# A change to a kernel

A Trainium2 kernel in raw Bass. Each change is traced through the code before it is run; then its result is given, and at the end why.

## The inputs

From the reference program:

~~~python
kernel_name = 'mk_vit_tower_postln_d4_tok_img256_r4_822c09'
~~~

The reference program's inputs, by name, type and shape:

~~~text
x: float32 [16, 3, 96, 96]
L0_tok_W: float32 [64, 768]
L0_tok_b: float32 [64]
L0_attn_ln_w: float32 [64]
L0_attn_ln_b: float32 [64]
L0_attn_Wu: float32 [64, 128]
L0_attn_bu: float32 [128]
L0_attn_Wv: float32 [64, 128]
L0_attn_bv: float32 [128]
L0_attn_Wbase: float32 [64, 128]
L0_attn_bbase: float32 [128]
L0_attn_q_w: float32 [1, 128]
L0_attn_q_b: float32 [1, 128]
L0_attn_k_w: float32 [1, 128]
L0_attn_k_b: float32 [1, 128]
L0_attn_w_rel: float32 [2047]
L0_attn_Wo: float32 [128, 64]
L0_attn_bo: float32 [64]
L0_ffn_gate_w: float32 [64, 8]
L0_ffn_gate_b: float32 [8]
L0_ffn_w1: float32 [8, 64, 256]
L0_ffn_b1: float32 [8, 256]
L0_ffn_w2: float32 [8, 256, 64]
L0_ffn_b2: float32 [8, 64]
L1_attn_nu_log: float32 [64]
L1_attn_theta_log: float32 [64]
L1_attn_gamma_log: float32 [64]
L1_attn_B_re: float32 [64, 64]
L1_attn_B_im: float32 [64, 64]
L1_attn_C_re: float32 [64, 64]
L1_attn_C_im: float32 [64, 64]
L1_ffn_router_w: float32 [8, 64]
L1_ffn_w1: float32 [8, 64, 64]
L1_ffn_b1: float32 [8, 64]
L1_ffn_w2: float32 [8, 64, 64]
L1_ffn_b2: float32 [8, 64]
L2_attn_Wq: float32 [64, 64]
L2_attn_Wk: float32 [64, 64]
L2_attn_Wv: float32 [64, 64]
L2_attn_Wo: float32 [64, 64]
L2_ffn_gamma: float32 [64]
L2_ffn_beta: float32 [64]
L2_ffn_Wr: float32 [64, 8]
L2_ffn_br: float32 [8]
L2_ffn_W1: float32 [8, 64, 128]
L2_ffn_b1: float32 [8, 128]
L2_ffn_W2: float32 [8, 128, 64]
L2_ffn_b2: float32 [8, 64]
L3_attn_W: float32 [64, 64]
L3_ffn_W1: float32 [64, 256]
L3_ffn_b1: float32 [256]
L3_ffn_Wg: float32 [256, 8]
L3_ffn_bg: float32 [8]
L3_ffn_Wd: float32 [8, 256, 64]
L3_ffn_bd: float32 [8, 64]
~~~

## The kernel

This version passes the check below. Parts that the changes do not touch are left out, as marked.

~~~python
from contextlib import ExitStack
import numpy as np
import concourse.bass as bass
from concourse import mybir
ALU = mybir.AluOpType
ACT = mybir.ActivationFunctionType
AX = mybir.AxisListType.X
F32 = mybir.dt.float32
BF16 = mybir.dt.bfloat16
I16, I32 = mybir.dt.int16, mybir.dt.int32
P = 128
IMAGES, SIDE, PATCH, CHANNELS = 16, 96, 16, 3
POS = (SIDE // PATCH) ** 2
TOK = IMAGES * POS
D = 64
HALF = TOK // 2
TT, NT = 96, HALF // 96
PER = IMAGES // 2
IN_K = CHANNELS * PATCH * PATCH // P
E = 8
CAP = -(-5 * TOK // (4 * E))
MPE = 1024
HEADS, DH, TOP = 4, 16, 8
SPAD = 40
QT = 5
LAST, HALF_KEYS = QT - 1, POS // 2
SCORE_UNITS = [(j, g) for j in (0, 1) for g in range(j + 1)] + [(LAST, s) for s in range(3)] \
    + [(j, g) for j in (2, 3) for g in range(j + 1)]
FT = 5
NEG = -1.0e30
EPS = 1e-5
FMAX = 3.4028234e38
PI = float(np.pi)
WIDTHS = [
# ... lines 35 to 48 left out
OFF = {}
# ... lines 50 to 53 left out
WCOLS = _at
GROUPS = {"tok": ("tok_w", "gamma_log"), "a0": ("bu", "bo_row"), "f0": ("gate_w", "w1_0"), "f0b": ("w2_0", "w2_0"),
          "cen": ("lru_c1", "b2_2"), "r1": ("lru_b1", "w1_1"), "r2": ("wq2", "w1_2"), "r3": ("W3", "Wd")}
CONST_WIDTHS = [("ident", P), ("ident2", P), ("centre", P), ("mean", 2), ("rope_c", POS), ("rope_s", POS), ("sign", 1),
                ("first", E), ("slot_id", E)]
COFF = {}
# ... lines 60 to 63 left out
CCOLS = _at
BCONST_WIDTHS = [("ones_tri", 2 * TT), ("ident", P), ("id2", D), ("selk", (QT + 1) * P), ("slot_base", 2 * NT * E)]
BOFF = {}
# ... lines 67 to 70 left out
BCOLS = _at
SEL1, SEL2 = 2 * E * P, E * P
SLOT_STEP = 1024
SAT = 3.3895313892515355e38
LIMIT_A = 2.0 ** -64
LIMIT_B = 0.5 * (1 + 2.0 ** -20) * 2.0 ** 64 / SAT
SEMS = """tok_w const bconst sels maskk patch0 patch1 patch2 patch3 patch4 patch5
w_a0 w_f0 w_f0b w_cen w_r1 w_r2 w_r3
zero3 rows_c wo_c cen_c wr_gam wr_bet_mm wr_bet rows_zero still topped replaced filled idrep
iota0 rows0 x0_t x0_ready slot slot_b slot_in disp x0_parts xd_done xd_in z0 h0_dve h0_act ys_done ys_in
put gate0 gate0_b gate0_in back
acc sq xc var sd rs bc hp xn
dve_step act_step pool_step
lru_exp lru_ang lru_sin lru_tab
proj_base proj_base_sw proj_v proj_u silu_base silu_v silu_u rope_tab rope_in q_ready k_ready qk_done kern_ready ctx_done uc_ready
logits exp_in exp_out onehot counted comb_split comb_turned comb_t ctf_ready gates z_done act_out gated y_done
guarded
lru_u lru_w
k_done q_done v2_done q_hi q_rest q_mid q_low q_parts k_parts k_bcast v2_ready score_mm score_red late_keys late_keys_in top_in top_out top_sum sub2 exp2_out norm2
prob2 prob2_t prob2_copied ctx2_done ctx2_ready
x3_done x3_ready s3_done h3_t h3_copied exp3_in exp3_out p3_ready p3_t p3_copied0 p3_copied1
h3_ready y3_done comb3_done wd_c logits3_T logits3_in bias3 bias3_c bias3_split hres hres_in tile3 ss
out_act out_dve stored""".split()
def tower(nc, patches, weights, consts, bconsts, sels, maskk, iota, rows0, bias3, scratch, out):
    with ExitStack() as ctx:
        def sb(name, shape, dt=F32):
            return ctx.enter_context(nc.sbuf_tensor(name, shape, dt))
        S = {n: ctx.enter_context(nc.semaphore(n)) for n in SEMS}
        X = sb("patch_sb", [P, IN_K, TOK])
        WT = sb("weights_sb", [P, WCOLS])
        CT = sb("consts_sb", [P, CCOLS])
        BT = sb("bconsts_sb", [P, BCOLS], BF16)
        SL = sb("selectors", [P, SEL1 + SEL2], BF16)
        def w(name, rows=P, r0=0):
            a, b = OFF[name]
            return WT[r0:r0 + rows, a:b]
        def c(name, rows=P, r0=0):
            a, b = COFF[name]
            return CT[r0:r0 + rows, a:b]
        def cb(name, rows=P, r0=0):
            a, b = BOFF[name]
            return BT[r0:r0 + rows, a:b]
        HP = sb("h", [P, HALF])
        XN = sb("xn", [P, HALF])
        XC = sb("centred", [P, HALF])
        SQ = sb("squares", [P, HALF])
        SD = sb("std", [P, 4 * NT])
        WRG, BRC = sb("router2_gamma", [P, 2 * E]), sb("router2_bias", [TT, E])
        RS = sb("rstd", [TT, 4 * NT])
# ... lines 120 to 123 left out
        V = sb("v_sb", [P, 8, P])
        RT = sb("rope_tables", [P, 4, POS])
        QP, QS, KP, KS = (sb(n, [P, TOK]) for n in ("qp", "qs", "kp", "ks"))
        QF, KF = sb("q_rot", [P, TOK]), sb("k_rot", [P, TOK])
        ST, KT = sb("s_biased", [P, 8, POS]), sb("kernel_T", [P, 8, POS])
        UC = sb("u_ctx", [P, TOK])
# ... lines 130 to 138 left out
        CTF = sb("combine_parts_T32", [P, HALF])
        idle_in = sb("idle_operand", [P, 512], BF16)
        RING, GRING = 8, 4
        HR = sb("hidden", [P, RING, 2, HALF])
        HG = sb("hidden_gated", [P, GRING, 2, HALF])
        DT = HR[0:CAP, :, :, :]
        SLOTS = E * CAP
        x_flat = X[:, :, :].rearrange("p k t -> p (k t)")
        x_bf = x_flat.bitcast(BF16)
        DS = [x_bf[0:TT, i * SLOTS:(i + 1) * SLOTS] for i in range(2 * NT)]
        in_x, n_x = NT * SLOTS, 2 * NT * D
        XR = x_flat[0:TT, in_x:in_x + n_x].rearrange("p (i d) -> p i d", d=D)
        XP = [x_bf[0:TT, 2 * (in_x + n_x) + j * n_x:2 * (in_x + n_x) + (j + 1) * n_x].rearrange("p (i d) -> p i d", d=D)
              for j in range(3)]
        IO = sb("slot_iota", [TT, SLOTS], I16)
        BR0 = sb("bias0_row", [P, E * D])
        XK = sb("x0_tok", [TT, 2 * NT, D])
        slot = sb("slot_of_token", [TT, 2 * NT])
        SLB = KP[:, :].rearrange("p (h n) -> p h n", h=2)
        XD = sb("x0_slots", [P, SLOTS // 2])
        HD = [[x[:, 0:4 * CAP] for x in pair] for pair in ((U, B1), (B2, UC))]
        YP, YN = (x[0:CAP, 0:E * D].rearrange("p (s f) -> p s f", s=2) for x in (KS, QP))
        YS = QF[0:CAP, 0:E * D].rearrange("p (e d) -> p e d", d=D)
        PB = QS[:, 0:HALF]
        RY, RX = sb("guard_y", [P, HALF]), sb("limits_y", [P, HALF])
# ... lines 164 to 170 left out
        ua, ub = sb("lru_ua", [P, TOK]), sb("lru_ub", [P, TOK])
        wst = sb("lru_state", [P, TOK])
        WC, WS = sb("lru_wc", [P, TOK]), sb("lru_ws", [P, TOK])
        QA = sb("q_parts12", [P, QT * P], BF16)
        QB = sb("q_part3_sel", [P, (QT + 1) * P], BF16)
        q2b = sb("q2_tmp", [D, QT * P], BF16)
        qres = sb("q_rest", [P, QT * P])
        KB = sb("k_parts_img", [P, POS * D], BF16)
        k1f = sb("k_rest", [TT, NT * P])
        kp3 = sb("k_parts_tok", [TT, 3, NT * P], BF16)
        SC = sb("scores", [P, QT, HEADS, SPAD])
        REP = sb("scores_rest", [P, QT, HEADS, SPAD])
        PR = sb("probs", [P, QT, HEADS, 64])
        top = sb("top8", [P, QT, HEADS, 8])
        X1 = X[:, :, :].rearrange("p k t -> p (k t)")
        SE = X1[:, 0:QT * HEADS * SPAD].rearrange("p (j h s) -> p j h s", j=QT, h=HEADS)
        TE = X1[:, QT * HEADS * SPAD:QT * HEADS * (SPAD + 8)].rearrange("p (j h s) -> p j h s", j=QT, h=HEADS)
        CUT = ((0, 3, 24), (3, QT, SPAD))
        d20 = [sb(f"row_stat{i}", [P, QT * HEADS]) for i in range(2)]
        PT = sb("probs_T", [P, 2, QT * P])
        VB = sb("v_blockdiag", [P, 2, IMAGES, 2 * DH])
        CX = sb("ctx2_sb", [P, HALF])
        XT = sb("x3_T", [P, HALF])
# ... lines 194 to 196 left out
        ET = sb("probs3_T", [POS, 8, P])
        HB = sb("h_by_image", [POS, PER, P])
        HH = HR[:, 0:2, :, :].rearrange("p c h n -> p c (h n)")
        BR = sb("bias3_rows", [65, E * D])
# ... lines 201 to 203 left out
        YM = X[:, :, :].rearrange("p k t -> p (k t)")[:, 0:FT * (E + 1) * D].rearrange("p (i d e) -> p i d e", e=E + 1, d=D)
        def pieces3(q):
            return ((0, D // 2), (D // 2, D)) if q >= FT - 2 else ((0, D),)
        def y3(q, a, b):
            bank = (4, 0, 1, 2, 3)[q] if a == 0 else {FT - 2: G + 1, FT - 1: MB}[q]
            return PS[0:64 if q == 0 else P, bank, 0:(b - a) * E]
        LT = sb("logits3_T", [P, P + 64])
        R = sb("residual", [P, FT, D])
        R2, ss = sb("residual_sq", [P, FT, D]), sb("square_sums", [P, FT])
        O = sb("out_sb", [P, FT, D])
        warm = sb("table_warm", [1, 32])
        PS = ctx.enter_context(nc.psum_tensor("ps", [P, 8, 512], F32))
        ZA, ZB, G, YB, MB = 0, 2, 4, 6, 7
        def two(bank, rows=P, r0=0):
            return PS[r0:r0 + rows, bank:bank + 2, 0:HALF]
        def flat2(bank, n, rows=P):
            return PS[0:rows, bank:bank + 2, :].rearrange("p b f -> p (b f)")[:, 0:n]
        def halves(ap):
            return ap.rearrange("p (h n) -> p h n", h=2)
# ... lines 223 to 228 left out
        psCT = PS[0:8 * E, MB, 128:128 + HALF // 2].bitcast(BF16)
        def cols(t):
            return slice(t * TT, (t + 1) * TT)
        psQ = PS[:, ZB:ZB + 2, 0:320].rearrange("p h (j r) -> p h j r", j=QT)
        def slots(x):
            return x[:, :].rearrange("p (j h r) -> p h j r", j=QT, h=2)
        def key_rows(engine, part, h):
            at = 64 + part * IMAGES + h * PER
            engine.dma_start(KB[at:at + PER, :], kp3[:, part, h * NT * D:(h + 1) * NT * D]).then_inc(S["k_bcast"], 16)
        def strips(x):
            return x.rearrange("p (n t) -> p t n", t=NT)
        def in_strips(x):
            return x.rearrange("p (t n) -> p t n", t=NT)
        def rows(h):
            return slice(h * 64, h * 64 + 64)
        def img(b):
            return (b % 2) * 64, b // 2
        FFN = {1: E // 2, 2: E}
        BASE = {1: 0, 2: E // 2}
        CHUNKS = E // 2 + E
        GATE_AT = {1: [G, ZA, ZB, G], 2: [G, ZA, G, ZB, ZA, G, ZB, ZA]}
        def staged(x):
            return x.rearrange("p (g s f) -> p s g f", g=2, s=2)
# ... lines 252 to 254 left out
        def bias0(s, g, j):
            at = 2 * (4 * g + 2 * s) + j
            return w("b1_0")[:, at:at + 1]
        def token_ids():
            return SLB[0:CAP, :, :].rearrange("p h n -> p (h n)")
        def put_rows(engine, e):
            return engine.tensor_scalar(DT[:, e, :, :].rearrange("p h n -> p (h n)"), token_ids(),
                                        c("slot_id", CAP)[:, e:e + 1], None, ALU.is_equal)
# ... lines 263 to 265 left out
            def load(group, sem):
                a, b = OFF[GROUPS[group][0]][0], OFF[GROUPS[group][1]][1]
                sp.dma_start(WT[:, a:b], weights[:, a:b]).then_inc(S[sem], 16)
# ... lines 269 to 305 left out
        def _(pool):
            steps = [0]
            def link(ins):
                steps[0] += 1
                ins.then_inc(S["pool_step"], 1)
                pool.wait_ge(S["pool_step"], steps[0])
            def split_tokens():
                for h in range(2):
                    at = slice(h * NT, (h + 1) * NT)
                    pool.wait_ge(S["x0_ready"], (h + 1) * NT)
                    link(pool.tensor_copy(XP[0][:, at, :], XK[:, at, :]))
                    link(pool.tensor_tensor(XR[:, at, :], XK[:, at, :], XP[0][:, at, :], ALU.subtract))
                    link(pool.tensor_copy(XP[1][:, at, :], XR[:, at, :]))
                    pool.tensor_tensor(XP[2][:, at, :], XR[:, at, :], XP[1][:, at, :], ALU.subtract)\
                        .then_inc(S["x0_parts"], 1)
            def gates32(n):
                pool.wait_ge(S["comb_t"], n)
                pool.tensor_copy(CTF[0:8 * E, :], CT3[0:8 * E, :]).then_inc(S["ctf_ready"], 1)
# ... lines 324 to 356 left out
                n = min(known, POS - 1 - known)
                cz, sz = ck[:, known:known + 1], sk[:, known:known + 1]
                cj, sj = ck[:, 1:n + 1], sk[:, 1:n + 1]
                new = slice(known + 1, known + n + 1)
                link(pool.tensor_scalar(tt1[:, 0:n], sj, sz, None, ALU.mult))
                link(pool.tensor_scalar(tt2[:, 0:n], sj, cz, None, ALU.mult))
                link(pool.tensor_scalar(ck[:, new], cj, cz, None, ALU.mult))
                link(pool.tensor_scalar(sk[:, new], cj, sz, None, ALU.mult))
                link(pool.tensor_tensor(ck[:, new], ck[:, new], tt1[:, 0:n], ALU.subtract))
                link(pool.tensor_tensor(sk[:, new], sk[:, new], tt2[:, 0:n], ALU.add))
                known += n
            pool.tensor_scalar(Cin[:, :], ck[:, :], par[:, 3:4], None, ALU.mult).then_inc(S["lru_tab"], 1)
            pool.tensor_scalar(Sin[:, :], sk[:, :], par[:, 3:4], c("sign"), ALU.mult, ALU.mult).then_inc(S["lru_tab"], 1)
            pool.tensor_scalar(Cout[:, :], ck[:, :], c("sign"), None, ALU.mult).then_inc(S["lru_tab"], 1)
            pool.tensor_scalar(Sout[:, :], sk[:, :], -1.0, None, ALU.mult).then_inc(S["lru_tab"], 1)
            gates32(1)
            pool.wait_ge(S["bconst"], 16)
            pool.tensor_copy(KB[0:64, :].rearrange("p (s e) -> p s e", s=POS),
                             cb("id2", 64).unsqueeze(1).to_broadcast([64, POS, D])).then_inc(S["idrep"], 1)
            pool.wait_ge(S["idrep"], 1)
            pool.tensor_copy(QB[64:120, :], cb("selk", 56, 64)).then_inc(S["idrep"], 1)
            pool.wait_ge(S["idrep"], 2)
            pool.wait_ge(S["w_r2"], 16)
            pool.tensor_scalar(WRG[:, :], w("Wr"), w("gam2"), None, ALU.mult).then_inc(S["wr_gam"], 1)
            for a, b, keys in CUT:
                pool.wait_ge(S["topped"], b * HEADS)
                pool.tensor_tensor(SE[:, a:b, :, 0:keys].rearrange("p j h s -> p (j h) s"),
                                   SC[:, a:b, :, 0:keys].rearrange("p j h s -> p (j h) s"),
                                   top[:, a:b, :, 0].rearrange("p j h -> p (j h)").unsqueeze(2)
                                   .to_broadcast([P, (b - a) * HEADS, keys]), ALU.subtract).then_inc(S["sub2"], 1)
            pool.wait_ge(S["top_sum"], 1)
# ... lines 388 to 403 left out
        def _(pe):
            mm = pe.matmul
            def idle(n, bank):
                for _ in range(n):
                    mm(PS[:, bank, :], idle_in[:, 0:P], idle_in[:, :], start=True, stop=True)
            def variance(k):
                idle(2, ZA)
                pe.wait_ge(S["sq"], k + 1)
                for t in range(NT):
                    last = mm(psVar[:, 2 * t:2 * t + 2], SQ[:, cols(t)], c("mean"),
                              start=True, stop=True)
                last.then_inc(S["var"], 1)
            def broadcast(dst, at):
                for t in range(NT):
                    for h in range(2):
                        last = mm(dst[rows(h), cols(t)], RS[:, at + 2 * t + h:at + 2 * t + h + 1].to_broadcast([TT, D]),
                                  c("ident", TT)[:, 0:TT], start=True, stop=True)
                last.then_inc(S["bc"], 1)
            def spread(k):
                bank = {1: ZB, 4: MB}.get(k, ZA)
                idle(0 if k in (1, 3, 4) else 3, bank)
                pe.wait_ge(S["rs"], k + 1)
                broadcast(psBC, 0)
                idle(1 if k == 1 else 2, bank)
            def residual(name, stop=False):
                mm(psY, c(name), HP[:, :], start=True, stop=stop, skip_group_check=True)
            def logits(n, src, weight):
                for t in range(NT):
                    last = mm(PS[0:TT, MB, 2 * E * t:2 * E * (t + 1)], src[:, cols(t)], weight, start=True, stop=True)
                last.then_inc(S["logits"], 1)
            def ffn(n, src):
# ... lines 435 to 438 left out
                def up(ch):
                    z = ZA if ch % 2 == 0 else ZB
                    if ch >= 2:
                        pe.wait_ge(S["act_out"], BASE[n] + ch - 1)
                    for h in range(2):
                        last = mm(PS[:, z + h, 0:HALF], w1[rows(h), ch, :], src[rows(h), :], start=True, stop=True)
                    last.then_inc(S["z_done"], 1)
                def gate(g, bank, after=None):
                    if after is not None:
                        pe.wait_ge(S["gated"], BASE[n] + after + 1)
                    for h in range(2):
                        last = mm(PS[:, bank + h, 0:HALF], sel[:, g, h, :], CT3[:, :], start=True, stop=True)
                    last.then_inc(S["gates"], 1)
                def down(ch):
                    pe.wait_ge(S["gated"], BASE[n] + ch + 1)
                    for h in range(2):
                        last = mm(PS[rows(h), YB, 0:HALF], w2[:, ch, :], HG[:, ch % GRING, h, :],
                                  start=False, stop=(ch == chunks - 1), skip_group_check=True)
                    last.then_inc(S["y_done"], 1)
                def bias2(start):
                    pe.wait_ge(S["ctf_ready"], n)
                    mm(psY, w(f"b2_{n}"), CTF[:, :], start=start, stop=False, skip_group_check=True)
# ... lines 461 to 484 left out
                else:
                    gate(0, G)
                    up(6)
                    up(7)
                    pe.wait_ge(S["hp"], 6)
                    residual("ident")
                    pe.wait_ge(S["act_out"], BASE[2] + 7)
# ... lines 492 to 506 left out
            def before_down(s):
                mm(psS[s].rearrange("p (g f) -> p g f", g=2), ones[:, 0:CAP], staged(BR0[:, :])[:, s],
                   start=True, stop=False, skip_group_check=True)
            def experts0():
# ... lines 511 to 513 left out
                def dispatch(i):
                    pe.wait_ge(S["disp"], i + 1)
                    for j in range(3):
                        for g in range(2):
                            last = mm(psD[rows(g), :], XP[j][:, i, :], DS[i][:, g * slots:(g + 1) * slots],
                                      start=(i == j == 0), stop=(i == 2 * NT - 1 and j == 2), skip_group_check=True)
                    return last
                def up(s):
                    pe.wait_ge(S["xd_in"], s + 1)
                    for r in range(2):
                        for ch in range(2):
                            for g in range(2):
                                j = 2 * r + ch
                                last = mm(PS[:, 2 * s + g, j * CAP:(j + 1) * CAP], w1[rows(g), 2 * s + r, ch, :],
                                          XD[rows(g), (2 * s + r) * CAP:(2 * s + r + 1) * CAP],
                                          start=True, stop=True)
                    last.then_inc(S["z0"], 1)
                def down(s):
                    for r in range(2):
                        for g in range(2):
                            e = 4 * g + 2 * s + r
                            pe.wait_ge(S["h0_act" if g == 0 else "h0_dve"], 4 * s + 2 * r + 2)
                            for ch in range(2):
                                last = mm(psS[s][:, (2 * g + r) * D:(2 * g + r + 1) * D], HD[s][g][:, (2 * r + ch) * CAP:(2 * r + ch + 1) * CAP], w2[:, e, ch, :],
                                          start=False, stop=(ch == 1), skip_group_check=True)
                    last.then_inc(S["ys_done"], 1)
                def bring_back(s):
                    pe.wait_ge(S["ys_in"], s + 1)
                    for g in range(2):
                        for r in range(2):
                            e = 4 * g + 2 * s + r
                            pe.wait_ge(S["put"], 4 * s + 2 * g + r + 1)
                            for h in range(2):
                                last = mm(psBack[rows(h), :], YS[:, e, :], DT[:, e, h, :],
                                          start=(s == g == r == 0), stop=(s == g == r == 1), skip_group_check=True)
                    return last
# ... lines 550 to 560 left out
                last.then_inc(S["counted"], 1)
                pe.wait_ge(S["hp"], 2)
                before_down(1)
                idle(1, ZB)
# ... lines 565 to 640 left out
            pe.wait_ge(S["silu_u"], 1)
            pe.wait_ge(S["hp"], 1)
            residual("ident")
            pe.wait_ge(S["wo_c"], 1)
            mm(psY, w("bo_row"), ones[:, :], start=False, stop=False, skip_group_check=True)
# ... lines 646 to 651 left out
            last.then_inc(S["ctx_done"], 1)
            idle(4, MB)
            pe.wait_ge(S["uc_ready"], 1)
            for h in range(2):
# ... lines 656 to 658 left out
            variance(1)
            pe.wait_ge(S["xc"], 2)
            pe.wait_ge(S["w_f0"], 16)
            logits(0, XC, w("gate_w"))
            pe.wait_ge(S["rows0"], 16)
            before_down(0)
            idle(1, ZB)
            for t in range(NT):
                last = pe.transpose(PS[0:TT, ZA, t * P:(t + 1) * P], XC[:, cols(t)], c("ident"))
            last.then_inc(S["x0_t"], 1)
            spread(1)
            experts0()
            residual("ident")
            idle(2, ZA)
            pe.wait_ge(S["guarded"], 1)
            mm(psY, c("centre"), RY[:, :], start=False, stop=True, skip_group_check=True).then_inc(S["acc"], 1)
            variance(2)
            spread(2)
            pe.wait_ge(S["w_r1"], 16)
            pe.wait_ge(S["hp"], 3)
            for bank, name in ((ZA, "lru_b1"), (ZB, "lru_b2")):
                for h in range(2):
                    last = mm(PS[:, bank + h, 0:HALF], w(name)[rows(h), :], HP[rows(h), :], start=True, stop=True)
                last.then_inc(S["lru_u"], 1)
            pe.wait_ge(S["cen_c"], 1)
            residual("ident")
            idle(9, MB)
            for which, (name, src) in enumerate((("lru_c1", WC), ("lru_c2", WS))):
                pe.wait_ge(S["lru_w"], which + 1)
                for h in range(2):
                    last = mm(PS[rows(h), YB, 0:HALF], w(name), src[:, h * HALF:(h + 1) * HALF],
                              start=False, stop=(which == 1), skip_group_check=True)
            last.then_inc(S["acc"], 1)
            variance(3)
            pe.wait_ge(S["xc"], 4)
            logits(1, XC, w("router_w"))
            spread(3)
            pe.wait_ge(S["hp"], 4)
            ffn(1, HP)
            variance(4)
            pe.wait_ge(S["w_r2"], 16)
            pe.wait_ge(S["xc"], 5)
            for t in range(NT):
                last = mm(PS[0:TT, ZA, t * P:(t + 1) * P], XC[:, cols(t)], w("wk"), start=True, stop=True)
            last.then_inc(S["k_done"], 1)
            spread(4)
            pe.wait_ge(S["hp"], 5)
            for h in range(2):
                last = mm(PS[:, ZB + h, 0:HALF], w("wq2")[rows(h), :],
                          HP[rows(h), :].rearrange("p (b n) -> p n b", n=POS), start=True, stop=True)
                last = mm(PS[:, ZB + h, HALF:320], w("wq2")[rows(h), :],
                          HP[rows(h), :].rearrange("p (b n) -> p n b", n=POS)[:, 8 * LAST:POS], start=True, stop=True)
            last.then_inc(S["q_done"], 1)
            for b8 in range(PER):
                for hp in range(2):
                    for h in range(2):
                        last = mm(PS[hp * 64:hp * 64 + POS, G + h, b8 * 32:(b8 + 1) * 32],
                                  HP[rows(h), b8 * POS:(b8 + 1) * POS],
                                  w("wv2")[rows(h), hp * 32:(hp + 1) * 32], start=True, stop=True)
            last.then_inc(S["v2_done"], 1)
            residual("ident")
# ... lines 720 to 788 left out
            pe.wait_ge(S["wr_gam"], 1)
            pe.wait_ge(S["xc"], 6)
            logits(2, XC, WRG[:, :])
            idle(1, ZA)
            pe.wait_ge(S["rs"], 6)
            broadcast(psBC2, 2 * NT)
            broadcast(psY, 0)
# ... lines 796 to 800 left out
            pe.wait_ge(S["w_r3"], 16)
            pe.wait_ge(S["hp"], 7)
            mm(PS[:, ZB, 0:HALF], w("W3"), HP[:, :], start=True, stop=True).then_inc(S["x3_done"], 1)
            for b8 in range(PER):
                last = pe.transpose(PS[0:POS, G + b8 // 4, (b8 % 4) * P:(b8 % 4 + 1) * P],
# ... lines 806 to 833 left out
            spread(7)
            pe.wait_ge(S["hp"], 8)
            w13 = w("w1_3").rearrange("p (c f) -> p c f", c=2)
            for ch in range(2):
# ... lines 838 to 841 left out
            def n3(q):
                return 64 if q == 0 else P
            def tok3(q, ch):
                return HH[:, ch, 4 * P:TOK] if q == 0 else HH[:, ch, (q - 1) * P:q * P]
# ... lines 846 to 853 left out
            def bias(q, a=0, b=D):
                mm(y3(q, a, b), one3[:, 0:n3(q)], BD3[:, a * E:b * E], start=True, stop=False, skip_group_check=True)
            def part(q, ch, a=0, b=D):
                return mm(y3(q, a, b), tok3(q, ch), wd[:, ch, a * E:b * E], start=False, stop=(ch == 1),
                          skip_group_check=True)
            def logits_T(ch):
                for q in range(1, FT):
                    mm(PS[32 * (q - 1):32 * (q - 1) + E, MB, 0:P], w("Wg")[:, ch * E:(ch + 1) * E], tok3(q, ch),
                       start=False, stop=(ch == 1), skip_group_check=True)
                return mm(PS[0:E, MB, P:P + 64], w("Wg")[:, ch * E:(ch + 1) * E], tok3(0, ch),
                          start=False, stop=(ch == 1), skip_group_check=True)
# ... lines 865 to 886 left out
        def _(act):
            steps = [0]
            def link(ins):
                steps[0] += 1
                ins.then_inc(S["act_step"], 1)
                act.wait_ge(S["act_step"], steps[0])
            def square(k, sem, count):
                act.wait_ge(S[sem], count)
                if k == 4:
                    act.activation(in_strips(SQ[:, :]), strips(psY), ACT.Square).then_inc(S["sq"], 1)
                else:
                    act.activation(SQ[:, :], psY, ACT.Square).then_inc(S["sq"], 1)
                act.wait_ge(S["var"], k + 1)
                if k == 5:
                    act.activation(SD[0:TT, 2 * NT:4 * NT], psVar, ACT.Sqrt, bias=eps[0:TT, 1:2], scale=1.0 + EPS)\
                       .then_inc(S["sd"], 1)
                act.activation(SD[0:TT, 0:2 * NT], psVar, ACT.Sqrt, bias=eps[0:TT, 0:1]).then_inc(S["sd"], 1)
            tables = [0]
            def table(func):
                tables[0] += 1
                act.activation(warm[:, tables[0]:tables[0] + 1], warm[:, 0:1], func)
            def hidden(n, func, chunk):
                for ch in chunk:
                    at = BASE[n] + ch
                    act.wait_ge(S["z_done"], at + 1)
                    if at >= RING:
                        act.wait_ge(S["gated"], at - RING + 1)
                    act.activation(HR[:, at % RING, :, :], two(ZA if ch % 2 == 0 else ZB), func,
                                   bias=w(f"b1_{n}")[:, ch:ch + 1]).then_inc(S["act_out"], 1)
# ... lines 916 to 928 left out
            act.wait_ge(S["proj_base"], 1)
            act.activation(halves(B1[:, :]), two(ZA), ACT.Silu, bias=w("bbase")).then_inc(S["silu_base"], 1)
            act.wait_ge(S["proj_base_sw"], 1)
            act.activation(halves(B2[:, :]), two(G), ACT.Silu, bias=w("bbase_sw")).then_inc(S["silu_base"], 1)
            act.wait_ge(S["silu_base"], 2)
            for dst, src, nm_ in ((QP, B1, "q_%s"), (QS, B2, "q_%s_sw")):
# ... lines 935 to 939 left out
            act.wait_ge(S["proj_u"], 1)
            act.activation(halves(U[:, :]), two(YB), ACT.Silu, bias=w("bu")).then_inc(S["silu_u"], 1)
            table(ACT.Sqrt)
            square(1, "acc", 2)
            act.wait_ge(S["x0_t"], 1)
            act.wait_ge(S["rs"], 2)
            for h in range(2):
                for t in range(NT):
                    act.activation(XK[:, h * NT + t, :], PS[0:TT, ZA, t * P + h * D:t * P + (h + 1) * D], ACT.Copy,
                                   scale=RS[:, 2 * t + h:2 * t + h + 1]).then_inc(S["x0_ready"], 1)
            table(ACT.Exp)
            act.wait_ge(S["exp_in"], 1)
            act.activation(ex[0:TT, :, :], t8[0][0:TT, :, :], ACT.Exp).then_inc(S["exp_out"], 1)
            act.wait_ge(S["slot_b"], 1)
            act.activation(SLB[:, :, :], two(ZB), ACT.Copy).then_inc(S["slot_in"], 1)
            table(ACT.Sqrt)
            act.wait_ge(S["xd_done"], 1)
            for s in range(2):
                act.activation(XD[:, 2 * s * CAP:2 * (s + 1) * CAP], psD[:, 2 * s * CAP:2 * (s + 1) * CAP], ACT.Copy)\
                   .then_inc(S["xd_in"], 1)
            for s in range(2):
                act.wait_ge(S["z0"], s + 1)
                for j in range(4):
                    act.activation(HD[s][0][:, j * CAP:(j + 1) * CAP], PS[:, 2 * s, j * CAP:(j + 1) * CAP], ACT.Relu,
                                   bias=bias0(s, 0, j)).then_inc(S["h0_act"], 1)
            act.wait_ge(S["gate0_b"], 1)
            act.activation(PB[:, :], psPB, ACT.Copy).then_inc(S["gate0_in"], 1)
            square(2, "acc", 3)
            square(3, "acc", 4)
            table(ACT.Gelu)
            act.wait_ge(S["w_r1"], 16)
            act.wait_ge(S["exp_in"], 2)
            act.activation(m6[2][0:TT, :], m6[1][0:TT, :], ACT.Tanh, scale=0.5).then_inc(S["exp_out"], 1)
            hidden(1, ACT.Gelu, range(E // 2))
            table(ACT.Sqrt)
            square(4, "y_done", BASE[2])
            table(ACT.Exp)
            for part in range(3):
                act.wait_ge(S["k_parts"], part + 1)
                key_rows(act, part, 1)
            act.wait_ge(S["q_rest"], 1)
            act.activation(q2b[:, :], qres[0:64, :], ACT.Copy).then_inc(S["q_mid"], 1)
            act.activation(QA[64:128, :], qres[64:128, :], ACT.Copy).then_inc(S["q_low"], 1)
            act.wait_ge(S["v2_done"], 1)
            for hp in range(2):
                for h in range(2):
                    act.activation(VB[hp * 64:hp * 64 + POS, :, h * PER:(h + 1) * PER, hp * DH:(hp + 1) * DH],
                                   PS[hp * 64:hp * 64 + POS, G + h, 0:256].rearrange("p (b a d) -> p a b d", a=2, d=DH),
                                   ACT.Copy).then_inc(S["v2_ready"], 1)
            act.wait_ge(S["late_keys"], 1)
            act.activation(SC[0:96, LAST, :, HALF_KEYS:POS],
                           PS[0:96, MB, 0:HEADS * HALF_KEYS].rearrange("p (h s) -> p h s", h=HEADS), ACT.Copy)\
               .then_inc(S["late_keys_in"], 1)
            act.wait_ge(S["top_in"], 1)
# ... lines 994 to 998 left out
            act.wait_ge(S["prob2_t"], 2)
            act.activation(PT[:, 1, :], flat2(ZB, QT * P), ACT.Copy).then_inc(S["prob2_copied"], 1)
            act.wait_ge(S["ctx2_done"], 1)
            act.activation(CX[:, :].rearrange("p (b n) -> p b n", n=POS),
                           PS[:, MB, 0:PER * SPAD].rearrange("p (b n) -> p b n", n=SPAD)[:, :, 0:POS],
                           ACT.Copy).then_inc(S["ctx2_ready"], 1)
            square(5, "acc", 5)
            table(ACT.Gelu)
# ... lines 1007 to 1014 left out
            act.wait_ge(S["x3_done"], 1)
            act.activation(XT[:, :], PS[:, ZB, 0:HALF], ACT.Copy).then_inc(S["x3_ready"], 1)
            act.wait_ge(S["h3_t"], 1)
            act.activation(HB[:, :, :].rearrange("p b d -> p (b d)"), flat2(G, PER * P, POS), ACT.Copy)\
# ... lines 1019 to 1035 left out
            act.wait_ge(S["logits3_T"], 1)
            act.activation(LT[:, :], PS[:, MB, 0:P + 64], ACT.Copy).then_inc(S["logits3_in"], 1)
            table(ACT.Exp)
            act.wait_ge(S["exp_in"], 4)
            act.activation(ex[:, 0:FT, :], t8[0][:, 0:FT, :], ACT.Exp).then_inc(S["exp_out"], 1)
            act.wait_ge(S["hres"], 1)
            act.activation(YM[0:64, 0, :, E], PS[0:64, YB, 0:D], ACT.Copy).then_inc(S["hres_in"], 1)
            act.activation(YM[:, 1:FT, :, E].rearrange("p (h b) d -> p h b d", b=2),
                           PS[:, YB, D:D + 2 * P].rearrange("p (b h d) -> p h b d", b=2, h=2), ACT.Copy)\
               .then_inc(S["hres_in"], 1)
            table(ACT.Sqrt)
            def squares3(q):
                p = 64 if q == 0 else P
                act.wait_ge(S["tile3"], q + 1)
                act.activation(R2[0:p, q, :], R[0:p, q, :], ACT.Square, accum_out=ss[0:p, q:q + 1]).then_inc(S["ss"], 1)
            def root3(a, b):
                act.wait_ge(S["ss"], b)
                act.activation(SD[:, a:b], ss[:, a:b], ACT.Sqrt, bias=eps[:, 0:1], scale=1.0 / D).then_inc(S["sd"], 1)
            def out3(q):
                p = 64 if q == 0 else P
                act.activation(O[0:p, q, :], R[0:p, q, :], ACT.Copy, scale=m6[5][0:p, q:q + 1]).then_inc(S["out_act"], 1)
            for q in range(3):
                squares3(q)
            root3(0, 3)
            squares3(3)
            root3(3, 4)
            act.wait_ge(S["rs"], 9)
            for q in range(3):
                out3(q)
            act.wait_ge(S["rs"], 10)
            out3(3)
            squares3(4)
            root3(4, FT)
        @block.vector
        def _(dve):
            steps = [0]
            def step(ins):
                steps[0] += 1
                ins.then_inc(S["dve_step"], 1)
            def sync():
                dve.wait_ge(S["dve_step"], steps[0])
            def link(ins):
                step(ins)
                sync()
            def centre_rows(a, parts, groups, sem):
                x = WT[0:parts, a:a + groups * D].rearrange("p (g d) -> p g d", d=D)
                link(dve.tensor_reduce(csum[0:parts, 0:groups], x, AX, ALU.add))
                sums = csum[0:parts, 0:groups].unsqueeze(2).to_broadcast([parts, groups, D])
                dve.scalar_tensor_tensor(x, sums, -1.0 / D, x, ALU.mult, ALU.add).then_inc(S[sem], 1)
            def variance(k):
                dve.wait_ge(S["sq"], k + 1)
                if k == 4:
                    dve.tensor_copy(in_strips(XC[:, :]), strips(psY)).then_inc(S["xc"], 1)
                else:
                    dve.tensor_copy(XC[:, :], psY).then_inc(S["xc"], 1)
                dve.wait_ge(S["sd"], k + 1 if k < 5 else k + 2)
                n = 4 * NT if k == 5 else 2 * NT
                dve.reciprocal(RS[:, 0:n], SD[0:TT, 0:n]).then_inc(S["rs"], 1)
            def normalise(k, dst, sem, spread=psBC):
                dve.wait_ge(S["bc"], k + 1 if k < 5 else k + 2)
                dve.tensor_tensor(dst, XC[:, :], spread, ALU.mult).then_inc(S[sem], 1)
            def col(x, p, n):
                return x[0:p, 0:n].unsqueeze(2).to_broadcast([p, n, E])
            def t_(x, p, n):
                return x[0:p, 0:n, :]
            def top_first(dst, score, best, tmp, mxi, p, n):
                link(dve.tensor_tensor(t_(tmp, p, n), t_(score, p, n), col(best, p, n), ALU.is_equal))
                link(dve.tensor_tensor(t_(tmp, p, n), t_(tmp, p, n),
                                       c("first", p).unsqueeze(1).to_broadcast([p, n, E]), ALU.mult))
                link(dve.tensor_reduce(mxi[0:p, 0:n], t_(tmp, p, n), AX, ALU.max))
                if dst is not None:
                    link(dve.tensor_tensor(t_(dst, p, n), t_(tmp, p, n), col(mxi, p, n), ALU.is_equal))
            def turned_gates(n):
                dve.wait_ge(S["comb_turned"], n)
                dve.tensor_copy(CT3[0:8 * E, :], psCT).then_inc(S["comb_t"], 1)
                if n == 2:
                    normalise(5, HP[:, :], "hp", psY)
# ... lines 1113 to 1124 left out
                def mark(i):
                    step(dve.match_replace(kept[0:p, i, :], best[0:p, i, :], lg[0:p, i, :], 3 * NEG))
# ... lines 1127 to 1149 left out
            def gate_hidden(n):
                for ch in range(FFN[n]):
                    at = BASE[n] + ch
                    dve.wait_ge(S["act_out"], at + 1)
                    if at >= GRING:
                        dve.wait_ge(S["y_done"], at - GRING + 1)
                    dve.wait_ge(S["gates"], at + 1)
                    dve.tensor_tensor(HG[:, at % GRING, :, :], HR[:, at % RING, :, :], two(GATE_AT[n][ch]), ALU.mult)\
                       .then_inc(S["gated"], 1)
# ... lines 1159 to 1170 left out
            variance(0)
            dve.wait_ge(S["xc"], 1)
            step(dve.tensor_copy(HP[:, :], XC[:, :]))
            normalise(0, QF[:, 0:HALF], "hp")
            dve.wait_ge(S["hp"], 1)
            dve.tensor_scalar(XN[:, :], QF[:, 0:HALF], w("ln_w"), w("ln_b"), ALU.mult, ALU.add).then_inc(S["xn"], 1)
            dve.wait_ge(S["w_a0"], 16)
# ... lines 1178 to 1183 left out
            def imgs(x):
                return x[:, :].rearrange("p (b n) -> p b n", b=IMAGES)
            def parity(x):
                return x[:, :].rearrange("p (q a n) -> p a q n", a=2, n=POS)
            def each_image(table):
                return table.unsqueeze(1).to_broadcast([P, IMAGES, POS])
# ... lines 1190 to 1193 left out
            link(dve.tensor_tensor(imgs(KS), imgs(B2), each_image(RT[:, 1, :]), ALU.mult))
            dve.tensor_tensor(KF[:, :], KP[:, :], KS[:, :], ALU.add).then_inc(S["k_ready"], 1)
            dve.wait_ge(S["rope_in"], 1)
            dve.tensor_tensor(imgs(QP), imgs(QP), tab_c, ALU.mult).then_inc(S["q_ready"], 1)
# ... lines 1198 to 1217 left out
            def router(n, scaled):
                p, k = TT, 2 * NT
                dve.wait_ge(S["logits"], n + 1)
                if scaled is not None:
                    dve.wait_ge(S["rs"], scaled + 1)
                    link(dve.tensor_tensor(lg[0:p, :, :], psL, col(RS, p, k), ALU.mult))
                if n == 0:
# ... lines 1225 to 1231 left out
            def in_order(x):
                return x.rearrange("p (h t) e -> p h t e", h=2)
            def by_tile(x):
                return x.rearrange("p (t h) e -> p h t e", h=2)
            def experts0():
                k = 2 * NT
                count = t8[1][0:TT, :, :]
                dve.wait_ge(S["counted"], 1)
                link(dve.tensor_tensor(count, psN, ohb[:, :, :], ALU.mult))
                dve.tensor_reduce(slot[:, :], count, AX, ALU.add).then_inc(S["slot"], 1)
                dve.wait_ge(S["slot"], 1)
                dve.wait_ge(S["iota0"], 16)
                for i in range(2 * NT):
                    dve.tensor_scalar(DS[i], IO[:, :], slot[:, i:i + 1], None, ALU.is_equal).then_inc(S["disp"], 1)
                dve.wait_ge(S["exp_out"], 1)
                link(dve.tensor_reduce(m6[2][0:TT, :], ex[0:TT, :, :], AX, ALU.add))
                dve.reciprocal(m6[3][0:TT, :], m6[2][0:TT, :]).then_inc(S["gate0"], 1)
                dve.wait_ge(S["slot_in"], 1)
                def put(s):
                    for g in range(2):
                        for r in range(2):
                            put_rows(dve, 4 * g + 2 * s + r).then_inc(S["put"], 1)
                def relu(s):
                    dve.wait_ge(S["z0"], s + 1)
                    for j in range(4):
                        dve.tensor_scalar(HD[s][1][:, j * CAP:(j + 1) * CAP], PS[:, 2 * s + 1, j * CAP:(j + 1) * CAP],
                                          bias0(s, 1, j), 0.0, ALU.add, ALU.max).then_inc(S["h0_dve"], 1)
                def finite(s):
                    dve.wait_ge(S["ys_done"], s + 1)
                    step(dve.tensor_scalar(YP[:, s, :], psS[s], 0.0, SAT, ALU.max, ALU.min))
                    step(dve.tensor_scalar(YN[:, s, :], psS[s], 0.0, -SAT, ALU.min, ALU.max))
                    sync()
                    dve.tensor_tensor(staged(YS[:, :, :].rearrange("p e d -> p (e d)"))[:, s], YP[:, s, :].rearrange("p (g f) -> p g f", g=2),
                                      YN[:, s, :].rearrange("p (g f) -> p g f", g=2),
                                      ALU.add).then_inc(S["ys_in"], 1)
                put(0)
                put(1)
                relu(0)
                relu(1)
                finite(0)
                finite(1)
                dve.wait_ge(S["gate0_in"], 1)
                dve.wait_ge(S["back"], 1)
                step(dve.tensor_tensor(RY[:, :], psBack, PB[:, :], ALU.mult))
                step(dve.tensor_scalar(nf[:, :], psBack, LIMIT_A, LIMIT_B, ALU.mult, ALU.mult))
                sync()
                link(dve.tensor_scalar(RX[:, :], nf[:, :], 1.0e4, None, ALU.mult))
                dve.copy_predicated(RY[:, :], nf[:, :], RX[:, :]).then_inc(S["guarded"], 1)
            variance(1)
            router(0, 1)
            link(dve.tensor_reduce(m6[0][0:TT, :], lg[0:TT, :, :], AX, ALU.max))
            top_first(None, lg, m6[0], t8[1], m6[1], TT, 2 * NT)
            dve.tensor_tensor(in_order(ohb[:, :, :]), by_tile(t8[1][0:TT, :, :]), by_tile(col(m6[1], TT, 2 * NT)), ALU.is_equal)\
               .then_inc(S["onehot"], 1)
            dve.tensor_tensor(t8[0][0:TT, :, :], lg[0:TT, :, :], col(m6[0], TT, 2 * NT), ALU.subtract)\
               .then_inc(S["exp_in"], 1)
            normalise(1, HP[:, :], "hp")
            experts0()
            variance(2)
            normalise(2, HP[:, :], "hp")
            dve.wait_ge(S["lru_tab"], 4)
            def by_image(ap):
                return ap[:, :].rearrange("p (h b n) -> p h b n", h=2, b=8)
            def over_images(tab):
                return tab[:, :].unsqueeze(1).unsqueeze(1).to_broadcast([P, 2, 8, POS])
            dve.wait_ge(S["lru_u"], 1)
            step(dve.tensor_tensor(by_image(ua), two(ZA).rearrange("p h (b n) -> p h b n", b=8), over_images(Cin), ALU.mult))
            dve.wait_ge(S["lru_u"], 2)
            link(dve.tensor_tensor(by_image(ub), two(ZB).rearrange("p h (b n) -> p h b n", b=8), over_images(Sin), ALU.mult))
            link(dve.tensor_tensor(ua[:, :], ua[:, :], ub[:, :], ALU.add))
            link(dve.tensor_tensor_scan(wst[:, :], rr[:, :], ua[:, :], 0.0, ALU.mult, ALU.add))
            dve.tensor_tensor(by_image(WC), by_image(wst), over_images(Cout), ALU.mult).then_inc(S["lru_w"], 1)
            dve.tensor_tensor(by_image(WS), by_image(wst), over_images(Sout), ALU.mult).then_inc(S["lru_w"], 1)
            variance(3)
            router(1, 3)
            normalise(3, HP[:, :], "hp")
            top2(1)
            gate_hidden(1)
            variance(4)
            dve.wait_ge(S["k_done"], 1)
            dve.wait_ge(S["rs"], 5)
            psK = PS[0:TT, ZA, 0:NT * P].rearrange("p (t h e) -> p h t e", t=NT, h=2)
            def by_half(x):
                return x.rearrange("p (h t e) -> p h t e", h=2, t=NT)
            link(dve.tensor_tensor(by_half(k1f[:, :]), psK, RS[:, 0:2 * NT].rearrange("p (t h) -> p h t", h=2)
                                   .unsqueeze(3).to_broadcast([TT, 2, NT, D]), ALU.mult))
            dve.tensor_copy(kp3[:, 0, :], k1f[:, :]).then_inc(S["k_parts"], 1)
            dve.wait_ge(S["bc"], 5)
            dve.tensor_tensor(strips(HP[:, :]), in_strips(XC[:, :]), in_strips(psBC), ALU.mult).then_inc(S["hp"], 1)
            dve.wait_ge(S["k_parts"], 1)
            link(dve.tensor_tensor(k1f[:, :], k1f[:, :], kp3[:, 0, :], ALU.subtract))
# ... lines 1323 to 1331 left out
            dve.wait_ge(S["wr_bet_mm"], 1)
            dve.tensor_tensor(BRC[:, :], PS[0:TT, MB, 0:E], w("br", TT), ALU.add).then_inc(S["wr_bet"], 1)
            for n, (j, g) in enumerate(SCORE_UNITS):
                keys = min(8, HALF_KEYS - 8 * g) if j == LAST else 8
# ... lines 1336 to 1374 left out
            variance(5)
            dve.wait_ge(S["bc"], 6)
            link(dve.tensor_tensor(XN[:, :], XC[:, :], psBC2, ALU.mult))
            dve.tensor_scalar(XN[:, :], XN[:, :], w("gam2"), w("bet2"), ALU.mult, ALU.add).then_inc(S["xn"], 1)
# ... lines 1379 to 1388 left out
            def s3(h):
                return PS[:, ZA + h, 0:4 * POS].rearrange("p (q m) -> p q m", q=4)
            def half3(x, h):
                return x[:, 4 * h:4 * h + 4]
            def row3(x, h):
                return half3(x, h).unsqueeze(2).to_broadcast([P, 4, POS])
# ... lines 1395 to 1407 left out
            def centre_wd(ch):
                dve.scalar_tensor_tensor(wd[:, ch], wd_sums[:, ch].unsqueeze(1).to_broadcast([P, D, E]), -1.0 / D,
                                         wd[:, ch], ALU.mult, ALU.add).then_inc(S["wd_c"], 1)
# ... lines 1411 to 1429 left out
            def rows3(q):
                return 64 if q == 0 else P
            def gated3(q, a, b):
                p = rows3(q)
                step(dve.tensor_tensor(YM[0:p, q, a:b, 0:E],
                                       y3(q, a, b).rearrange("p (d e) -> p d e", e=E),
                                       comb[0:p, q, :].unsqueeze(1).to_broadcast([p, b - a, E]), ALU.mult))
            def summed3(q, a, b):
                p = rows3(q)
                dve.wait_ge(S["hres_in"], 1 if q == 0 else 2)
                sync()
                ins = dve.tensor_reduce(R[0:p, q, a:b], YM[0:p, q, a:b, :], AX, ALU.add)
                if b == D:
                    ins.then_inc(S["tile3"], 1)
                else:
                    step(ins)
            def rstd3(n, a, b):
                dve.wait_ge(S["sd"], 10 + n)
                dve.reciprocal(m6[5][:, a:b], SD[:, a:b]).then_inc(S["rs"], 1)
            done = 0
            for q in range(FT):
# ... lines 1451 to 1459 left out
            rstd3(2, 4, FT)
            dve.wait_ge(S["rs"], 11)
            dve.tensor_scalar(O[:, FT - 1, :], R[:, FT - 1, :], m6[5][:, FT - 1:FT], None, ALU.mult)\
               .then_inc(S["out_dve"], 1)
def _constants():
    cst = np.zeros((P, CCOLS), np.float32)
    bcs = np.zeros((P, BCOLS), np.float32)
    def put(dst, off, name, a, r0=0):
        s, e = off[name]
        dst[r0:r0 + a.shape[0], s:e] = a.reshape(a.shape[0], -1)
# ... lines 1470 to 1480 left out
    put(cst, COFF, "first", np.tile(E - np.arange(E), (P, 1)))
# ... lines 1482 to 1485 left out
    put(bcs, BOFF, "slot_base", np.tile(SLOT_STEP * np.arange(E), 2 * NT).reshape(1, -1))
# ... lines 1487 to 1494 left out
    put(bcs, BOFF, "selk", np.tile(hit, (3, 1)).astype(np.float32), 64)
# ... lines 1496 to 1507 left out
def _pack(i):
    pk = np.zeros((P, WCOLS), np.float32)
    def put(name, a, r0=0):
        s, e = OFF[name]
        pk[r0:r0 + a.shape[0], s:e] = a.reshape(a.shape[0], -1)
    def col(name, a):
        put(name, a.reshape(-1, 1))
    def both(name, a):
        put(name, a)
        put(name, a, 64)
    def diag(name, a):
        r, n = a.shape
        s, e = OFF[name]
        pk[0:r, s:s + n] = a
        pk[r:2 * r, s + n:e] = a
    def over(name, a):
        put(name, np.tile(a.reshape(1, -1), (P, 1)))
    def swap(a):
        return np.concatenate([a[..., 64:], a[..., :64]], -1)
    put("tok_w", i["L0_tok_W"].T.reshape(IN_K, P, D).transpose(1, 0, 2))
    put("tok_b_row", np.tile(i["L0_tok_b"], 2).reshape(1, -1))
# ... lines 1529 to 1547 left out
    put("bo_row", np.tile(i["L0_attn_bo"], 2).reshape(1, -1))
    def parts(name, b2):
        diag(name, np.tile(b2, (4, 1)))
# ... lines 1551 to 1587 left out
def kernel(**inputs):
# ... lines 1589 to 1594 left out
    arrays = {
# ... lines 1596 to 1601 left out
        "iota": np.tile((SLOT_STEP * np.arange(E)[:, None] + np.arange(CAP)[None, :] + 1).reshape(1, -1), (TT, 1))
        .astype(np.int16),
        "rows0": i["L0_ffn_b2"].reshape(1, -1),
        "bias3": np.tile(i["L3_ffn_bd"].T.reshape(1, -1), (3, 1)).astype(np.float32),
    }
    nc = bacc.Bacc("TRN2", target_bir_lowering=False, num_devices=1)
    args = [nc.dram_tensor(n, a.shape, mybir.dt.from_np(a.dtype), kind="ExternalInput").ap()
            for n, a in arrays.items()]
    scratch = nc.dram_tensor("k_scratch", (3, TOK, D), BF16, kind="Internal").ap()
    out = nc.dram_tensor("out_0", (TOK, D), F32, kind="ExternalOutput").ap()
# ... lines 1612 to 1615 left out
~~~

## The check

Each version is built for the chip and then run in the instruction-level simulator with its race detector on. The run must end, and the outputs must be finite and agree with the reference within bounds. A version can fail by a data race, a semaphore race, a deadlock, NaN or inf, wrong values, a read of memory that it has not written, or a refusal by the build. The simulator fills memory that was never written with NaN and refuses most reads of bytes that still belong to an earlier tile.

## Change 1, to the kernel above

~~~diff
--- before.py
+++ after.py
@@ -85,7 +85,7 @@
 proj_base proj_base_sw proj_v proj_u silu_base silu_v silu_u rope_tab rope_in q_ready k_ready qk_done kern_ready ctx_done uc_ready
 logits exp_in exp_out onehot counted comb_split comb_turned comb_t ctf_ready gates z_done act_out gated y_done
 guarded
-lru_u lru_w
+lru_u lru_w rstd_lru
 k_done q_done v2_done q_hi q_rest q_mid q_low q_parts k_parts k_bcast v2_ready score_mm score_red late_keys late_keys_in top_in top_out top_sum sub2 exp2_out norm2
 prob2 prob2_t prob2_copied ctx2_done ctx2_ready
 x3_done x3_ready s3_done h3_t h3_copied exp3_in exp3_out p3_ready p3_t p3_copied0 p3_copied1
@@ -369,6 +369,9 @@
             pool.tensor_scalar(Sin[:, :], sk[:, :], par[:, 3:4], c("sign"), ALU.mult, ALU.mult).then_inc(S["lru_tab"], 1)
             pool.tensor_scalar(Cout[:, :], ck[:, :], c("sign"), None, ALU.mult).then_inc(S["lru_tab"], 1)
             pool.tensor_scalar(Sout[:, :], sk[:, :], -1.0, None, ALU.mult).then_inc(S["lru_tab"], 1)
+            pool.wait_ge(S["xc"], 3)
+            pool.wait_ge(S["rstd_lru"], 2)
+            pool.tensor_tensor(HP[:, :], XC[:, :], KS[:, 0:HALF], ALU.mult).then_inc(S["hp"], 1)
             gates32(1)
             pool.wait_ge(S["bconst"], 16)
             pool.tensor_copy(KB[0:64, :].rearrange("p (s e) -> p s e", s=POS),
@@ -673,16 +676,23 @@
             pe.wait_ge(S["guarded"], 1)
             mm(psY, c("centre"), RY[:, :], start=False, stop=True, skip_group_check=True).then_inc(S["acc"], 1)
             variance(2)
-            spread(2)
             pe.wait_ge(S["w_r1"], 16)
-            pe.wait_ge(S["hp"], 3)
+            pe.wait_ge(S["xc"], 3)
             for bank, name in ((ZA, "lru_b1"), (ZB, "lru_b2")):
                 for h in range(2):
-                    last = mm(PS[:, bank + h, 0:HALF], w(name)[rows(h), :], HP[rows(h), :], start=True, stop=True)
+                    last = mm(PS[:, bank + h, 0:HALF], w(name)[rows(h), :], XC[rows(h), :], start=True, stop=True)
                 last.then_inc(S["lru_u"], 1)
+            pe.wait_ge(S["rs"], 3)
+            for h in range(2):
+                for t in range(NT):
+                    last = mm(PS[:, G + h, cols(t)], RS[:, 2 * t + h:2 * t + h + 1].to_broadcast([TT, P]),
+                              c("ident", TT)[:, 0:TT], start=True, stop=True)
+            last.then_inc(S["bc"], 1)
             pe.wait_ge(S["cen_c"], 1)
+            idle(6, MB)
+            pe.wait_ge(S["hp"], 3)
             residual("ident")
-            idle(9, MB)
+            idle(4, MB)
             for which, (name, src) in enumerate((("lru_c1", WC), ("lru_c2", WS))):
                 pe.wait_ge(S["lru_w"], which + 1)
                 for h in range(2):
@@ -965,6 +975,9 @@
             act.wait_ge(S["gate0_b"], 1)
             act.activation(PB[:, :], psPB, ACT.Copy).then_inc(S["gate0_in"], 1)
             square(2, "acc", 3)
+            act.wait_ge(S["bc"], 3)
+            for h in range(2):
+                act.activation(KS[rows(h), 0:HALF], PS[rows(h), G + h, 0:HALF], ACT.Copy).then_inc(S["rstd_lru"], 1)
             square(3, "acc", 4)
             table(ACT.Gelu)
             act.wait_ge(S["w_r1"], 16)
@@ -1288,7 +1301,6 @@
             normalise(1, HP[:, :], "hp")
             experts0()
             variance(2)
-            normalise(2, HP[:, :], "hp")
             dve.wait_ge(S["lru_tab"], 4)
             def by_image(ap):
                 return ap[:, :].rearrange("p (h b n) -> p h b n", h=2, b=8)
@@ -1299,6 +1311,9 @@
             dve.wait_ge(S["lru_u"], 2)
             link(dve.tensor_tensor(by_image(ub), two(ZB).rearrange("p h (b n) -> p h b n", b=8), over_images(Sin), ALU.mult))
             link(dve.tensor_tensor(ua[:, :], ua[:, :], ub[:, :], ALU.add))
+            dve.wait_ge(S["rstd_lru"], 2)
+            link(dve.tensor_tensor(ua[:, :].rearrange("p (h n) -> p h n", h=2), ua[:, :].rearrange("p (h n) -> p h n", h=2),
+                                   two(G), ALU.mult))
             link(dve.tensor_tensor_scan(wst[:, :], rr[:, :], ua[:, :], 0.0, ALU.mult, ALU.add))
             dve.tensor_tensor(by_image(WC), by_image(wst), over_images(Cout), ALU.mult).then_inc(S["lru_w"], 1)
             dve.tensor_tensor(by_image(WS), by_image(wst), over_images(Sout), ALU.mult).then_inc(S["lru_w"], 1)
~~~

### Trace

1. Diff hunks in order.
 - SEMS gains `rstd_lru`.
 - Pool, after the four `lru_tab` products: waits on `xc` 3 and `rstd_lru` 2, then HP = XC * KS[:, 0:HALF], incrementing `hp`.
 - PE: `spread(2)` is gone. The lru matmuls read XC after `xc` 3 and write banks 0 to 3. A broadcast of RS to 128 rows goes into banks 4 and 5 (G, G+1) and increments `bc`. Idles on bank 7 are now 6 and 4, with a wait on `hp` 3 between them.
 - ACT, after `square(2)`: waits on `bc` 3 and copies the two row halves of G and G+1 into KS, one `rstd_lru` increment each.
 - DVE: `normalise(2)` is gone, with its waits on `bc` 3.
 - DVE: after the sum into ua, waits on `rstd_lru` 2 and multiplies ua by `two(G)`.

2. Is the arithmetic the same? TOK = 16*36 = 576, HALF = 288, TT = 96, NT = 3. Formerly HP = XC * rstd, then `w(name)` times HP in the rows of half h. The product is linear and rstd depends only on token column and half, so it can be applied after the matmul. The bank for half h takes `RS[:, 2 * t + h:...]` for t = 0, 1, 2: columns 0, 2, 4 for h = 0 and 1, 3, 5 for h = 1. `c("ident", TT)` spreads each over columns 0:96, 96:192 and 192:288. ua viewed as "p (h n)" has the same h as `by_image`, whose order is h b n. Cin and Sin act per lane and position and are multiplied in first, which commutes. The scan still gets a scaled ua, because the scaling comes before it. The difference is fp32 rounding only.

3. Is KS right for HP? ACT copies `PS[rows(h), G + h, 0:HALF]` into `KS[rows(h), 0:HALF]`: partitions 0..63 get half 0 and 64..127 get half 1. That is the layout `broadcast` produced. All 128 rows and 288 columns are written before the Pool read, and `rstd_lru` 2 covers both copies.

4. Operand legality. Pool reads XC and KS and writes HP, all SBUF, so the Trainium skill's bar on GpSimd touching PSUM is kept. The DVE product has one PSUM input, `two(G)`, and one SBUF input. The broadcast matmul has K = 96, M = 128, N = 96, within one bank. Each uses start=True; the PSUM page says that clears bits, not data, so the earlier column blocks stay.

5. Counts. `bc`: spread(0), spread(1), the new block = 3, then spread(3) = 4; `normalise(3)` waits for 4. `hp`: DVE gives 1 and 2, Pool gives 3, `normalise(3)` gives 4, and PE waits for 4 before `ffn(1)`. `rs` still reaches 3 in `variance(2)`, and `xc` reaches 3 there too.

6. Can an increment of `hp` from DVE be confused with Pool's? The DVE increment to 2 precedes `experts0`, hence precedes `xc` 3, for which Pool waits. The increment to 4 follows `xc` 4, which follows `sq` 4, `acc` 4 and PE's wait on `hp` 3. The increments are ordered both ways.

7. WAR on HP: could Pool overwrite it while PE still reads? The previous reader is `residual("ident")` after `experts0()`. It is issued before the matmul that increments `acc`; matmuls complete in order, so `acc` 3 covers it. ACT's `square(2)` waits for `acc` 3, DVE for `sq` 3, Pool for `xc` 3. Closed.

8. WAR on XC: the new readers are the lru matmuls and Pool. `variance(3)` rewrites XC after `sq` 4, from `acc` 4. The last of the `acc` 4 matmuls comes after PE's lru matmuls and after `hp` 3, so both readers have finished.

9. WAR on KS: it held YP in `finite`, read by the DVE add that increments `ys_in`. PE's `bring_back` waits on that, and the chain `back`, `guarded`, `acc` 3, `rs` 3, `bc` 3 precedes the ACT copy. The rope use is earlier still.

10. Banks 4 and 5: what remains in use there when the broadcast starts? PE waits on `rs` 3, which follows `sd` 3 and therefore ACT's read of psVar, wherever that sits. psBack, psPB and psD readers precede `guarded`. Afterwards ACT reads G, and DVE reads it only after `rstd_lru` 2, so the two readers never meet in a bank. The next PE writer, variance(3) or `gate(0, G)`, follows `lru_w`, which follows the DVE read.

11. Banks 0 to 3: the lru matmuls now wait only on `xc` 3, not `hp` 3. The old occupants (the z0 readers among them) finish before `guarded`. Could ACT still be reading psVar there? Its definition is left out. The calls `idle(2, ZA)`, the former `idle(3, ZA)` ahead of `rs`, and `idle(1, ZB)` after `variance(1)` rule out banks 0 and 2; `logits` right after `variance(1)` and `variance(3)` speaks against 7, and the DVE copy of psY during psVar against 6. Banks 1 and 3 are not excluded by a printed line, though G or G+1 fits too. This stays an unseen point, not a found fault.

12. psY: `residual("ident")` with its start=True writes bank 6 after `hp` 3, which follows `xc` 3, and that follows `sq` 3. Both readers, ACT square and DVE copy, are done.

13. Deadlock? PE needs `xc` 3 and `rs` 3 from DVE's `variance(2)`, which needs ACT's `sd` 3. ACT then needs `bc` 3, given by PE before its `hp` 3 wait. Pool needs ACT's copies; PE's `hp` 3 needs Pool, whose `lru_tab` products are earlier in its queue. DVE needs `lru_tab` 4, `lru_u` 2 and `rstd_lru` 2, none of which depends on DVE beyond `variance(2)`. Pool's later `gates32(1)` needs `comb_t` 1, which comes from the router after `variance(3)`. There is no cycle.

14. RS lifetime: PE's broadcast reads RS; `variance(3)` rewrites it after `sq` 4, later than `acc` 4. On DVE, ua is linked before and after the new product, so neither the in-place read nor the scan is early.

15. Weighing: every new access closes with a printed wait. The riskiest is the earlier write of banks 1 and 3 against psVar, for which the definition is not printed. Next is the read of G by ACT and by DVE, which `dve.wait_ge(S["rstd_lru"], 2)` separates. The forecast is a pass, with a PSUM race as the remaining risk.

Verdict before the run: it passes the check (chance of passing: 83 in 100).

### Result

The version passed the check. It also gave the right result on a Trainium2 chip.

## Why change 1 passed

A near version failed with a data race:

~~~text
PsumBankConflict: PSUM bank conflict (core 0): DVE READ(ps) and the earlier Activation READ(ps) both use PSUM bank 4, partitions 0-31, and nothing orders them: the earlier instruction is Activation instruction #43 and engine DVE is only synchronized with Activation instructions through #42.
Prior Instruction I-1228 : ACT Activation wait:S[bc]>=3 out=[dt.float32@ks_set:[[576, 64], [1, 288]]] in=[dt.float32@ps_set+2048:[[4096, 64], [1, 288]], 0, 1, 0] func=ActivationFunctionType.Copy  update:S[rstd_lru]++1
[cut]
~~~

From that version to this one:

~~~diff
--- before.py
+++ after.py
@@ -1312,5 +1312,5 @@
             link(dve.tensor_tensor(by_image(ub), two(ZB).rearrange("p h (b n) -> p h b n", b=8), over_images(Sin), ALU.mult))
             link(dve.tensor_tensor(ua[:, :], ua[:, :], ub[:, :], ALU.add))
-            dve.wait_ge(S["bc"], 3)
+            dve.wait_ge(S["rstd_lru"], 2)
             link(dve.tensor_tensor(ua[:, :].rearrange("p (h n) -> p h n", h=2), ua[:, :].rearrange("p (h n) -> p h n", h=2),
                                    two(G), ALU.mult))
~~~

The weakest place is PSUM banks 4 and 5 (G and G+1), which now have two readers on different engines: ACT copies them into KS with `act.activation(KS[rows(h), 0:HALF], PS[rows(h), G + h, 0:HALF], ACT.Copy)`, and DVE multiplies ua by `two(G)`. Both need the data of PE's broadcast, which increments `bc` to 3.

The rule comes from the PSUM skill page and the message alike: two engines may not use one bank and 32-partition quadrant at once, reads against reads included.

The line that keeps it right is `dve.wait_ge(S["rstd_lru"], 2)` before the DVE product. Each ACT copy increments `rstd_lru` once, so 2 means that both have finished.

The near version had `dve.wait_ge(S["bc"], 3)` there. That orders DVE behind PE's write but not behind ACT's copies. Its message names a DVE read and an earlier Activation read of bank 4, partitions 0-31, and gives the ACT instruction: the copy waiting on `S[bc]>=3` and updating `S[rstd_lru]`. The DVE instruction's id is cut, but the one differing line makes it the `two(G)` product.

The rest holds too: rstd depends only on half and token, so scaling after the matmul is equal up to rounding, and `hp` still reaches 3 before `residual("ident")`.

The trace in hindsight. The forecast was right. Step 10 decided it: "DVE reads it only after `rstd_lru` 2, so the two readers never meet in a bank"; step 15 names the same line. The "`residual("ident")` with its start=True" of step 12 agrees with the printed helper. Step 11 rested on left-out lines (where psVar lies), as did step 10's remarks on psBack, psPB and psD. The pass settles both doubts for this version in the simulator, and the chip run gave the right result.

To carry over. When a change lets a second engine read a PSUM bank, check that its wait is on the first reader's completion, not only on the write that both readers wait for.
